# A change to a kernel

A Trainium2 kernel in raw Bass. Each change is traced through the code before it is run; then its result is given, and at the end why.

## The inputs

From the reference program:

~~~python
kernel_name = 'mk_seq_preln_d1_jaxref_r8_e69fda'
_drawn_inputs = setup_inputs
def setup_inputs(seed: int=0):
    np.random.seed(seed)
    _w = jnp.asarray
    def _L0_attn_setup():
        import jax, jax.numpy as jnp
        import numpy as np
        B, S, D_IN, D_OUT = (4, 256, 256, 256)
        key = jax.random.key(seed)
        k1, k2, k3, k4 = jax.random.split(key, 4)
        x = jax.random.normal(k1, (B, S, D_IN), dtype=jnp.float32)
        scale = 1.0 / np.sqrt(D_IN)
        Wq = jax.random.normal(k2, (D_IN, D_OUT), dtype=jnp.float32) * scale
        Wk = jax.random.normal(k3, (D_IN, D_OUT), dtype=jnp.float32) * scale
        Wv = jax.random.normal(k4, (D_IN, D_OUT), dtype=jnp.float32) * scale
        return {'x': x, 'Wq': Wq, 'Wk': Wk, 'Wv': Wv}
    _L0_attn_in = _L0_attn_setup()
    def _L0_ffn_setup():
        import jax, jax.numpy as jnp
        import numpy as np
        B, S, H = (4, 128, 256)
        E = 16
        K = 2
        I = 128
        N_SHARED = 2
        I_SHARED = I * N_SHARED
        RATIO = 0.1
        EPS = 1e-09
        def _swiglu(x, wg, wu, wd):
            return jax.nn.silu(x @ wg) * (x @ wu) @ wd
        key = jax.random.key(seed)
        ks = jax.random.split(key, 9)
        scale = 0.02
        x = jax.random.normal(ks[0], (B, S, H), dtype=jnp.float32)
        centroids = jax.random.normal(ks[1], (E, H), dtype=jnp.float32)
        gate_bias = jnp.zeros((E,), dtype=jnp.float32)
        wg_s = jax.random.normal(ks[2], (H, I_SHARED), dtype=jnp.float32) * scale
        wu_s = jax.random.normal(ks[3], (H, I_SHARED), dtype=jnp.float32) * scale
        wd_s = jax.random.normal(ks[4], (I_SHARED, H), dtype=jnp.float32) * scale
        wg = jax.random.normal(ks[5], (E, H, I), dtype=jnp.float32) * scale
        wu = jax.random.normal(ks[6], (E, H, I), dtype=jnp.float32) * scale
        wd = jax.random.normal(ks[7], (E, I, H), dtype=jnp.float32) * scale
        return {'x': x, 'centroids': centroids, 'gate_bias': gate_bias, 'wg_s': wg_s, 'wu_s': wu_s, 'wd_s': wd_s, 'wg': wg, 'wu': wu, 'wd': wd}
    _L0_ffn_in = _L0_ffn_setup()
    _d = {'L0_attn_x': _L0_attn_in['x'], 'L0_attn_Wq': _L0_attn_in['Wq'], 'L0_attn_Wk': _L0_attn_in['Wk'], 'L0_attn_Wv': _L0_attn_in['Wv'], 'L0_ffn_centroids': _L0_ffn_in['centroids'], 'L0_ffn_gate_bias': _L0_ffn_in['gate_bias'], 'L0_ffn_wg_s': _L0_ffn_in['wg_s'], 'L0_ffn_wu_s': _L0_ffn_in['wu_s'], 'L0_ffn_wd_s': _L0_ffn_in['wd_s'], 'L0_ffn_wg': _L0_ffn_in['wg'], 'L0_ffn_wu': _L0_ffn_in['wu'], 'L0_ffn_wd': _L0_ffn_in['wd']}
    _x0 = _d['L0_attn_x']
    _d['L0_attn_x'] = jax.random.normal(jax.random.fold_in(jax.random.key(seed), 1), (4, 512, 256), dtype=_x0.dtype)
    del _x0
    return _d
def setup_inputs(seed=0):
    import zlib
    import numpy as np
    out = dict(_drawn_inputs(seed))
    spreads = {'L0_ffn_gate_bias': (0.0, 0.8)}
    factors = {'L0_ffn_centroids': 8.0,
     'L0_ffn_wg_s': 8.0,
     'L0_ffn_wu_s': 8.0,
     'L0_ffn_wd_s': 8.0,
     'L0_ffn_wg': 6.837,
     'L0_ffn_wu': 6.769,
     'L0_ffn_wd': 6.769}
    for name, (base, spread) in spreads.items():
        noise = np.random.default_rng([zlib.crc32(name.encode()), seed]).standard_normal(out[name].shape)
        drawn = base * np.exp(spread * noise) if base else spread * noise
        out[name] = jnp.asarray(drawn.astype(out[name].dtype))
    for name, factor in factors.items():
        out[name] = (out[name] * factor).astype(out[name].dtype)
    return out
~~~

## The kernel

This version passes the check below. Parts that the changes do not touch are left out, as marked.

~~~python
from contextlib import ExitStack
import concourse.bass as bass
from concourse import mybir
P = 128
ALU = mybir.AluOpType
ACT = mybir.ActivationFunctionType
AX = mybir.AxisListType.X
F32 = mybir.dt.float32
F32R = mybir.dt.float32r
BF16 = mybir.dt.bfloat16
U32 = mybir.dt.uint32
I32 = mybir.dt.int32
LEAST_LOGIT = -87.0
LN_EPS = 1e-5
GATE_EPS = 1e-9
SHARED_RATIO = 0.1
MASKED = -1e30
RING = 8
ID_BITS = 4
IDS = 8
def block_causal_attention_and_moe(
    nc: bass.Bass, x, Wq, Wk, Wv, centroids, gate_bias, wg_s, wu_s, wd_s, wg, wu, wd, out
):
    B, S, D = x.shape
    E, _, I = wg.shape
    TILES = B * S // P
    BT = S // P
    KC = D // P
    HALVES = wg_s.shape[1] // I
    assert D == 256 and I == P and BT == 4 and E == 16 and HALVES == 2
    SCALE = float(D) ** -0.5
    EXPERT_TILES = 2 * TILES + E
    GROUPS = EXPERT_TILES // RING
    WORDS = EXPERT_TILES // IDS
    LIST_TILES = TILES + 1
    IDLE_TILES = EXPERT_TILES - 2 * TILES
    LIST_ROWS = LIST_TILES * P
    ROW = D + 2
    WE = KC * 2 * I + D
    CT = 2
    CHUNKS = TILES // CT
    RESULTS = 2 * TILES * P
    expert_rows = nc.dram_tensor("expert_rows", (E * LIST_ROWS + IDLE_TILES * P, ROW), F32, kind="Internal").ap()
    expert_out = nc.dram_tensor("expert_out", (RESULTS, D), F32, kind="Internal").ap()
    ctx = ExitStack()
    with ctx:
        def sb(name, shape, dt=F32):
            return ctx.enter_context(nc.sbuf_tensor(name, shape, dt))
        def sem(name):
            return ctx.enter_context(nc.semaphore(name))
# ... lines 51 to 58 left out
        ident = sb("ident", [P, P])
# ... lines 60 to 67 left out
        cen_hi = sb("cen_hi", [P, KC, E], F32R)
        cen_lo = sb("cen_lo", [P, KC, E], F32R)
# ... lines 70 to 82 left out
        logit = sb("logit", [P, BT, E])
# ... lines 84 to 107 left out
        with ExitStack() as attention:
            def asb(name, shape, dt=F32):
                return attention.enter_context(nc.sbuf_tensor(name, shape, dt))
            xn = asb("xn", [P, BT, D])
            x2 = asb("x2", [P, BT, D])
            probs = asb("probs", [P, 2, S])
            wqkT = x2[:].rearrange("p (w c) n -> p w c n", w=2)
            xT_hi = asb("xT_hi", [P, KC, S], F32R)
            xT_lo = asb("xT_lo", [P, KC, S], F32R)
            qT_hi = asb("qT_hi", [P, KC, S], F32R)
            qT_lo = asb("qT_lo", [P, KC, S], F32R)
            v_hi = asb("v_hi", [P, BT, D], F32R)
            v_lo = asb("v_lo", [P, BT, D], F32R)
            pT_hi = asb("pT_hi", [P, 2, S], F32R)
            pT_lo = asb("pT_lo", [P, 2, S], F32R)
            x2T_hi, x2T_lo = pT_hi, pT_lo
            hs_hi = asb("hs_hi", [P, HALVES, S], F32R)
            hs_lo = asb("hs_lo", [P, HALVES, S], F32R)
            hs = asb("hs", [P, HALVES, S])
            wqk_raw = probs[:].rearrange("p w (c n) -> p w c n", c=KC)
        template = sb("template", [P, ROW])
        cnt = sb("cnt", [P, E])
        cnt_i = sb("cnt_i", [P, E], I32)
        tiles_f = sb("tiles_f", [P, E])
        ends = sb("ends", [P, E])
        gap = sb("gap", [P, E])
        pad_at = sb("pad_at", [P, E], U32)
        past = sb("past", [1, EXPERT_TILES, E])
        skipped = sb("skipped", [1, EXPERT_TILES, E])
# ... lines 137 to 155 left out
        bank = ctx.enter_context(nc.psum_tensor("bank", [P, 8, 512], F32))
# ... lines 157 to 160 left out
        c_step = sem("c_step")
# ... lines 162 to 168 left out
        ln1_done = sem("ln1_done")
        ln2_stats = sem("ln2_stats"); ln2_mv = sem("ln2_mv"); ln2_ve = sem("ln2_ve"); ln2_rstd = sem("ln2_rstd")
        ln2_done = sem("ln2_done")
        rows_copied = sem("rows_copied"); rows_named = sem("rows_named")
        rows_free = sem("rows_free")
        pe_xT = sem("pe_xT"); a_xT = sem("a_xT"); d_xT = sem("d_xT")
        pe_qT = sem("pe_qT"); a_qT = sem("a_qT"); d_qT = sem("d_qT")
        pe_v = sem("pe_v"); a_v = sem("a_v"); d_v = sem("d_v")
        pe_s = sem("pe_s"); d_max = sem("d_max"); d_nbias = sem("d_nbias"); a_exp = sem("a_exp")
        pe_pT = sem("pe_pT"); a_pT = sem("a_pT"); d_pT = sem("d_pT")
        pe_o = sem("pe_o"); d_rinv = sem("d_rinv"); d_o = sem("d_o")
        pe_x2T = sem("pe_x2T"); a_x2T = sem("a_x2T"); d_x2T = sem("d_x2T")
        pe_logit = sem("pe_logit"); d_logit = sem("d_logit"); a_en = sem("a_en")
        apart = sem("apart")
        r_step = sem("r_step")
        ROUTE_STEPS = 14
        sum_step = sem("sum_step"); sum_done = sem("sum_done")
        hot_done = sem("hot_done"); ranks = sem("ranks"); ranks_read = sem("ranks_read")
        slots_done = sem("slots_done"); weights_done = sem("weights_done")
        pads_done = sem("pads_done"); template_made = sem("template_made"); padded = sem("padded"); tiles_done = sem("tiles_done"); words_done = sem("words_done")
        sent = sem("sent")
        pe_g = sem("pe_g"); pe_u = sem("pe_u"); a_gs = sem("a_gs"); d_hs = sem("d_hs")
        a_hs = sem("a_hs"); hs_split = sem("hs_split"); pe_down = sem("pe_down"); d_shared = sem("d_shared")
        ld_t = [sem(f"ld_t{k}") for k in range(RING)]
        pe_t = sem("pe_t"); a_t = sem("a_t"); d_t = sem("d_t"); d_dest = sem("d_dest")
# ... lines 194 to 203 left out
        def need(eng, s, v):
            if not isinstance(v, int) or v > 0:
                eng.wait_ge(s, v)
        def wait_apart(eng, s, v):
            eng.wait_ge(s, v)
            if not isinstance(v, int):
                eng.sem_inc(apart, 1)
        def over_batches(eng, body, after=None):
            body(0, first=True, last=False)
            with eng.Fori(1, B - 1) as b:
                body(b, first=False, last=False)
            body(B - 1, first=False, last=True)
        position = [0]
        def pipelined(eng, stages, begin=None):
            def group(q, first, last, extra=0):
                if begin:
# ... lines 220 to 237 left out
            group(GROUPS - 1, False, True, extra=2)
        def split3(pe, acc, hi, lo, rhi, rlo, first, last):
            pe.matmul(acc, lo, rhi, start=first, stop=False)
            pe.matmul(acc, hi, rlo, start=False, stop=False)
            return pe.matmul(acc, hi, rhi, start=False, stop=last)
        SP_LISTS = 9
        def pad_lists(eng, first, end):
            eng.wait_ge(template_made, 1)
            eng.wait_ge(pads_done, 1)
            for e in range(first, end):
                row = eng.value_load(pad_at[0:1, e:e + 1], min_val=0, max_val=E * LIST_ROWS - P)
                eng.dma_start(expert_rows[bass.ds(row, P), :], template[:]).then_inc(padded, 16)
        STAT_TILES = [range(0, BT), range(BT, TILES - BT), range(TILES - BT, TILES)]
        block = ctx.enter_context(nc.Block())
        @block.sync
        def _(sp):
# ... lines 254 to 260 left out
            def gate_up(k, half):
                return w_raw[:, k, 0:KC * 2 * I].rearrange("p (c n) -> p c n", c=KC)[:, :, half * I:(half + 1) * I]
            for k in range(HALVES):
                for half, w in enumerate((wg_s, wu_s)):
                    sp.dma_start(gate_up(k, half), w[:, k * I:(k + 1) * I].rearrange("(c p) i -> p c i", p=P)).then_inc(ld_w[k], 16)
                sp.dma_start(w_raw[:, k, KC * 2 * I:WE], wd_s[k * I:(k + 1) * I, :]).then_inc(ld_w[k], 16)
            sp.dma_start(bias_all[:], gate_bias.rearrange("(a e) -> a e", a=1).broadcast_to([P, E])).then_inc(ld_bias, 16)
            sp.wait_ge(consts, 1)
            sp.dma_start(expert_rows[E * LIST_ROWS:, :].rearrange("(j p) r -> p j r", p=P),
                         padding.unsqueeze(1).broadcast_to([P, IDLE_TILES, ROW])).then_inc(filled, 16)
            with sp.Fori(0, E // 2) as m:
                for k in range(2):
# ... lines 273 to 278 left out
            def load_tile(q, k):
                if not isinstance(q, int):
                    wait_apart(sp, d_dest, 2 * (RING * (q - 1) + k + 1))
                    wait_apart(sp, pe_t, RING * (q - 1) + k + 1)
                row = sp.value_load(tile_at[0:1, bass.ds(RING * q + k, 1)], min_val=0, max_val=E * LIST_ROWS + IDLE_TILES * P - P)
                sp.dma_start(ring[:, k, :], expert_rows[bass.ds(row, P), :]).then_inc(ld_t[k], 16)
# ... lines 285 to 301 left out
        def _(pool):
            g = nc.gpsimd
            done = [0]
            def step(ins):
                done[0] += 1
                ins.then_inc(c_step, 1)
                pool.wait_ge(c_step, done[0])
            def make_padding(rows_):
                step(g.memset(rows_, 0.0))
                step(g.iota(rows_[:, D:D + 1].bitcast(U32), pattern=[[0, 1]], base=RESULTS, channel_multiplier=1))
# ... lines 312 to 332 left out
            def rsqrt(nth, tiles, mean_var, plus_eps, rs, mv_ready, added, ready):
                n = tiles.stop - tiles.start
                wait_apart(pool, mv_ready, nth + 1)
                g.tensor_scalar(plus_eps[:, tiles], mean_var[:, tiles, 1], LN_EPS, None, ALU.add).then_inc(added, 1)
                wait_apart(pool, added, nth + 1)
                g.tensor_tensor(rs[:, tiles], plus_eps[:, tiles], minus_half[:, 0:n], ALU.pow).then_inc(ready, 1)
            def weights_lo(s, e, k):
                wait_apart(pool, w_hi_done, s + 1)
                g.tensor_tensor(w_lo[:, bass.ds(e, 1), :], w_raw[:, k:k + 1, :], w_hi[:, bass.ds(e, 1), :].bitcast(F32),
                                ALU.subtract).then_inc(w_lo_done, 1)
            def shared_lo(b):
                for half in range(HALVES):
                    wait_apart(pool, a_hs, HALVES * b + half + 1)
                    g.tensor_tensor(hs_lo[:, half, :], hs[:, half, :], hs_hi[:, half, :].bitcast(F32),
                                    ALU.subtract).then_inc(hs_split, 1)
            def send_rows(b):
                pool.wait_ge(filled, 16)
                wait_apart(pool, weights_done, b + 1)
                g.tensor_copy(rows[:, :, :, D].bitcast(U32), result_row[:]).then_inc(rows_named, 1)
                g.tensor_copy(rows[:, :, :, D + 1], weight[:]).then_inc(rows_named, 1)
                wait_apart(pool, rows_named, 3 * b + 2)
                g.tensor_scalar(result_row[:], result_row[:], float(2 * BT * P), None, ALU.add).then_inc(rows_named, 1)
                wait_apart(pool, rows_named, 3 * b + 3)
                wait_apart(pool, rows_copied, 2 * (b + 1))
                wait_apart(pool, slots_done, b + 1)
                for c in range(2):
                    for t in range(BT):
                        g.indirect_dma_start(expert_rows, bass.IndirectOffsetOnAxis(slot_u[:, c, t:t + 1], 0),
                                             rows[:, c, t, :], None).then_inc(sent, 16)
            def free_rows(b):
                pool.wait_ge(sent, 16 * 2 * BT * (b + 1))
                pool.sem_inc(rows_free, 1)
            pool.sem_inc(rows_free, 1)
            for nth, tiles in enumerate(STAT_TILES):
                rsqrt(nth, slice(tiles.start, tiles.stop), mv1, veps1, rstd1, ln1_mv, ln1_ve, ln1_rstd)
            for n in range(HALVES):
                weights_lo(n, E + n, n)
            def batch(b, first, last):
                weights_lo(HALVES + BT * b, BT * b, 0)
                if not first:
                    shared_lo(b - 1)
                for n in range(1, BT - 1):
                    weights_lo(HALVES + BT * b + n, BT * b + n, n % 2)
                rsqrt(b, slice(0, BT), mv2, veps2, rstd2, ln2_mv, ln2_ve, ln2_rstd)
                weights_lo(HALVES + BT * b + BT - 1, BT * b + BT - 1, (BT - 1) % 2)
                if not first:
                    send_rows(b - 1)
                    free_rows(b - 1)
            over_batches(pool, batch)
            pool.wait_ge(pe_xT, KC * B)
            step(g.memset(template[:], 0.0))
            g.iota(template[:, D:D + 1].bitcast(U32), pattern=[[0, 1]], base=RESULTS, channel_multiplier=1).then_inc(template_made, 1)
            send_rows(B - 1)
            def scatter_results(q, k):
                wait_apart(pool, a_y, RING * q + k + 1)
                g.indirect_dma_start(expert_out, bass.IndirectOffsetOnAxis(dest[:, k:k + 1], 0),
                                     y_sb[:, k, :], None, bounds_check=RESULTS - 1, oob_is_err=False).then_inc(sc_y[k], 16)
            with pool.Fori(0, GROUPS) as q:
                for k in range(RING):
                    scatter_results(q, k)
        @block.scalar
        def _(act):
            a = nc.scalar
            def weights_hi(s, e, k, nth):
                act.wait_ge(ld_w[k], 48 * (nth + 1))
                a.activation(w_hi[:, bass.ds(e, 1), :], w_raw[:, k:k + 1, :], ACT.Copy).then_inc(w_hi_done, 1)
            act.wait_ge(ld_wv, 16)
            a.activation(wv_hi[:], wv_raw, ACT.Copy).then_inc(wv_done, 1)
            for n in range(2):
                act.wait_ge(wT_done, n + 1)
                a.activation(wqkT[:, n].rearrange("p c n -> p (c n)"), bank[:, n, :], ACT.Copy).then_inc(wT_copied, 1)
            def transposed(b, made, mine, hi, at, freed, freed_at, chunks=range(KC)):
                need(act, freed, freed_at)
                for c in chunks:
                    act.wait_ge(made, KC * b + c + 1)
                    a.activation(hi[:, c, :], bank[:, at + c, :], ACT.Copy).then_inc(mine, 1)
            def gates(b):
                act.wait_ge(d_logit, 2 * (b + 1))
                a.activation(en[:], logit[:], ACT.Exp, scale=-1.0).then_inc(a_en, 1)
            def copy_rows(b):
                act.wait_ge(filled, 16)
                wait_apart(act, rows_free, b + 1)
                wait_apart(act, ln2_done, BT * (b + 1))
                for c in range(2):
                    a.activation(rows[:, c, :, 0:D], x2[:], ACT.Copy).then_inc(rows_copied, 1)
            def shared_silu(b):
                for half in range(HALVES):
                    act.wait_ge(pe_g, HALVES * b + half + 1)
                    a.activation(hs[:, half, :], bank[:, half, :], ACT.Silu).then_inc(a_gs, 1)
            def shared_hi(b):
                for half in range(HALVES):
                    act.wait_ge(d_hs, HALVES * b + half + 1)
                    a.activation(hs_hi[:, half, :], hs[:, half, :], ACT.Copy).then_inc(a_hs, 1)
            def batch(b, first, last):
                need(act, pe_o, BT * b)
                for n in range(2):
                    act.wait_ge(pe_v, 2 * b + n + 1)
                    a.activation(v_hi[:, 2 * n:2 * n + 2, :].rearrange("p t d -> p (t d)"), bank[:, n, :],
                                 ACT.Copy).then_inc(a_v, 1)
                for m in range(KC):
                    act.wait_ge(pe_qT, KC * b + m + 1)
                    a.activation(qT_hi[:, m, :], bank[:, 2 + m, :], ACT.Copy).then_inc(a_qT, 1)
                if not first:
                    transposed(b - 1, pe_x2T, a_x2T, x2T_hi, 4, pe_o, BT * b)
                weights_hi(HALVES + BT * b, BT * b, 0, 2 * b + 1)
                def exps(n):
                    i, cols = BT - 1 - n, (BT - n) * P
                    act.wait_ge(d_nbias, BT * b + n + 1)
                    need(act, pe_pT, BT * b + max(n - 1, 0))
                    a.activation(probs[:, n % 2, 0:cols], bank[:, 6 + n % 2, 0:cols], ACT.Exp, bias=nbias[:, i:i + 1],
                                 scale=SCALE, accum_out=rsum[:, i:i + 1]).then_inc(a_exp, 1)
                def probsT(n):
                    cols = (BT - n) * P
                    act.wait_ge(pe_pT, BT * b + n + 1)
                    need(act, pe_o, BT * b + max(n - 1, 0))
                    a.activation(pT_hi[:, n % 2, 0:cols], bank[:, n % 2, 0:cols], ACT.Copy).then_inc(a_pT, 1)
                exps(0)
                exps(1)
                if not first:
                    gates(b - 1)
                weights_hi(HALVES + BT * b + 1, BT * b + 1, 1, 2 * b + 1)
                if not first:
                    shared_silu(b - 1)
                probsT(0)
                exps(2)
                if not first:
                    shared_hi(b - 1)
                probsT(1)
                exps(3)
                weights_hi(HALVES + BT * b + 2, BT * b + 2, 0, 2 * b + 2)
                probsT(2)
                if not last:
                    transposed(b + 1, pe_xT, a_xT, xT_hi, 6, pe_s, BT * (b + 1), [0])
                probsT(3)
                if not last:
                    transposed(b + 1, pe_xT, a_xT, xT_hi, 6, pe_s, BT * (b + 1), [1])
                if not first:
                    copy_rows(b - 1)
                weights_hi(HALVES + BT * b + 3, BT * b + 3, 1, 2 * b + 2)
            transposed(0, pe_xT, a_xT, xT_hi, 6, None, 0)
            act.wait_ge(a_done, 1)
            a.activation(a_hi[:].rearrange("p c n -> p (c n)"), bank[:, 2, :], ACT.Copy).then_inc(a_hi_done, 1)
            act.wait_ge(cenT, 1)
            a.activation(cen_hi[:], bank[:, 3, 0:KC * E].rearrange("p (c e) -> p c e", c=KC),
                         ACT.Copy).then_inc(cen_hi_done, 1)
            for n in range(HALVES):
                weights_hi(n, E + n, n, 0)
            over_batches(act, batch)
            transposed(B - 1, pe_x2T, a_x2T, x2T_hi, 6, pe_o, BT * B)
            gates(B - 1)
            shared_silu(B - 1)
            copy_rows(B - 1)
            shared_hi(B - 1)
            pad_lists(act, SP_LISTS, E)
            def tile_hi(q, k):
                J = RING * q + k
                act.wait_ge(pe_t, J + 1)
                a.activation(gT_hi[:, k % 4, :], bank[:, k % 2, 0:D], ACT.Copy).then_inc(a_t, 1)
            def silu(q, k):
                J = RING * q + k
                act.wait_ge(pe_gu, J + 1)
                a.activation(sg[:, k % 2, :], bank[:, 2 + k % 2, 0:I], ACT.Silu).then_inc(a_silu, 1)
            def hidden_hi(q, k):
                J = RING * q + k
                act.wait_ge(pe_hT, J + 1)
                a.activation(hT_hi[:, k % 2, :], bank[:, 4 + k % 2, 0:P], ACT.Copy).then_inc(a_hT, 1)
            def keep_results(q, k):
                J = RING * q + k
                act.wait_ge(pe_y, J + 1)
                if not isinstance(q, int) or q > 0:
                    act.wait_ge(sc_y[k], 16 * q)
                a.activation(y_sb[:, k, :], bank[:, 6 + k % 2, 0:D], ACT.Copy, scale=gate[:, k:k + 1]).then_inc(a_y, 1)
            pipelined(act, [(2, tile_hi), (0, silu), (-1, hidden_hi), (-2, keep_results)])
            for n in range(CHUNKS):
# ... lines 507 to 509 left out
        def _(dve):
            v = nc.vector
            def res_tile(b, t):
                return res[:, bass.ds(BT * b + t, 1), :].rearrange("p a d -> p (a d)") if not isinstance(b, int) \
                    else res[:, BT * b + t, :]
            def stats_of_inputs(tiles):
                for t in tiles:
                    v.bn_stats(stats1[:, t, :], res[:, t, :]).then_inc(ln1_stats, 1)
                dve.wait_ge(ln1_stats, tiles[-1] + 1)
                for t in tiles:
                    ins = v.bn_aggr(mv1[:, t, :], stats1[:, t, :])
                ins.then_inc(ln1_mv, 1)
            def normalized_input(b):
                dve.wait_ge(ln1_rstd, 1 if isinstance(b, int) and b == 0 else len(STAT_TILES))
                need(dve, pe_xT, KC * b)
                for t in range(BT):
                    at = BT * b + t
                    one = slice(at, at + 1) if isinstance(b, int) else bass.ds(at, 1)
                    v.tensor_scalar(xn[:, t, :], res_tile(b, t), mv1[:, one, 0], rstd1[:, one],
                                    ALU.subtract, ALU.mult).then_inc(ln1_done, 1)
            def batch_stats(b):
                wait_apart(dve, ln2_stats, BT * (b + 1))
                for t in range(BT):
                    ins = v.bn_aggr(mv2[:, t, :], stats2[:, t, :])
                ins.then_inc(ln2_mv, 1)
            def normalized(b):
                dve.wait_ge(ln2_rstd, b + 1)
                for t in range(BT):
                    v.tensor_scalar(x2[:, t, :], res_tile(b, t), mv2[:, t, 0:1], rstd2[:, t:t + 1],
                                    ALU.subtract, ALU.mult).then_inc(ln2_done, 1)
            def sub(dst, src, hi):
                return v.tensor_tensor(dst, src, hi.bitcast(F32), ALU.subtract)
            def transposed(b, his, mine, lo, hi, at, freed, freed_at, chunks=range(KC)):
                need(dve, freed, freed_at)
                for c in chunks:
                    dve.wait_ge(his, KC * b + c + 1)
                    sub(lo[:, c, :], bank[:, at + c, :], hi[:, c, :]).then_inc(mine, 1)
# ... lines 547 to 557 left out
            dve.wait_ge(cen_hi_done, 1)
            sub(cen_lo[:], bank[:, 3, 0:KC * E].rearrange("p (c e) -> p c e", c=KC), cen_hi[:]).then_inc(cen_done, 1)
            dve.wait_ge(ld_x[B - 1], 16)
            stats_of_inputs(STAT_TILES[2])
            n_step = [0]
            def step(ins):
                n_step[0] += 1
                ins.then_inc(r_step, 1)
                wait_apart(dve, r_step, step_base[0] + n_step[0])
            step_base = [0]
            def over_e(ap):
                return ap.unsqueeze(3).broadcast_to([P, 2, BT, E])
            def both_experts(ap):
                return ap.unsqueeze(1).broadcast_to([P, 2, BT, E])
            def choose(b):
                step_base[0], n_step[0] = ROUTE_STEPS * b, 0
                if isinstance(b, int) and b == 0:
                    dve.wait_ge(ld_bias, 16)
                wait_apart(dve, a_en, b + 1)
                step(v.tensor_scalar(en[:], en[:], 1.0, None, ALU.add))
                step(v.reciprocal(aff[:], en[:]))
                step(v.tensor_tensor(biased[:], aff[:], bias_all[:].unsqueeze(1).broadcast_to([P, BT, E]), ALU.add))
                for t in range(BT):
                    ins = v.max(top8[:, t, :], biased[:, t, :])
                step(ins)
                for t in range(BT):
                    ins = v.max_index(top8_at[:, t, :], top8[:, t, :], biased[:, t, :])
                step(ins)
                step(v.tensor_copy(top_at[:].rearrange("p c t -> p t c"), top8_at[:, :, 0:2]))
                step(v.tensor_tensor(hot[:], iota_f[:, 0:E].unsqueeze(1).unsqueeze(1).broadcast_to([P, 2, BT, E]),
                                     over_e(top_at[:]), ALU.is_equal))
                v.tensor_tensor(hot_b[:, 0:BT], hot[:, 0], hot[:, 1], ALU.add).then_inc(hot_done, 1)
            def take_ranks(b, at=5):
                wait_apart(dve, ranks, b + 1)
                v.tensor_tensor(pos[:], bank[:, at, 0:BT * E].rearrange("p (t e) -> p t e", t=BT),
                                list_at[:].unsqueeze(1).broadcast_to([P, BT, E]), ALU.add).then_inc(ranks_read, 1)
            def weigh(b):
                step(v.tensor_tensor(picked[:], hot[:], both_experts(aff[:]), ALU.mult))
                step(v.tensor_reduce(taff[:], picked[:], AX, ALU.add))
                step(v.tensor_tensor(tsum[:], taff[:, 0], taff[:, 1], ALU.add))
                step(v.tensor_scalar(tsum[:], tsum[:], GATE_EPS, None, ALU.add))
                step(v.reciprocal(tsum[:], tsum[:]))
                wait_apart(dve, rows_free, b + 1)
                v.tensor_tensor(weight[:], taff[:], tsum[:].unsqueeze(1).broadcast_to([P, 2, BT]), ALU.mult).then_inc(weights_done, 1)
            def place(b):
                wait_apart(dve, ranks_read, b + 1)
                v.tensor_reduce(in_batch[:], hot_b[:, 0:BT].rearrange("p t e -> p e t"), AX, ALU.add).then_inc(sum_step, 1)
                step(v.tensor_tensor(picked[:], hot[:], both_experts(pos[:]), ALU.mult))
                wait_apart(dve, sum_step, b + 1)
                v.tensor_tensor(hot_sum[:], hot_sum[:], in_batch[:], ALU.add).then_inc(sum_done, 1)
                step(v.tensor_reduce(slot_f[:], picked[:], AX, ALU.add))
                v.tensor_copy(slot_u[:], slot_f[:]).then_inc(slots_done, 1)
                assert n_step[0] == ROUTE_STEPS
            def shared_hidden(b, *halves):
                for half in halves:
                    dve.wait_ge(a_gs, HALVES * b + half + 1)
                    dve.wait_ge(pe_u, HALVES * b + half + 1)
                    v.tensor_tensor(hs[:, half, :], hs[:, half, :], bank[:, 4 + half, :], ALU.mult).then_inc(d_hs, 1)
            def add_shared(b):
                for n in range(2):
                    wait_apart(dve, pe_down, 2 * b + n + 1)
                    r = res[:, bass.ds(BT * b + 2 * n, 2), :].rearrange("p t d -> p (t d)")
                    v.scalar_tensor_tensor(out=r, in0=bank[:, 4 + n, :], scalar=SHARED_RATIO, in1=r,
                                           op0=ALU.mult, op1=ALU.add).then_inc(d_shared, 1)
            def clamped(b, at=4):
                for n in range(2):
                    dve.wait_ge(pe_logit, 2 * b + n + 1)
                    v.tensor_scalar(logit[:, 2 * n:2 * n + 2, :],
                                    bank[:, at + n, :].rearrange("p (t n) -> p t n", t=2)[:, :, 0:E],
                                    LEAST_LOGIT, None, ALU.max).then_inc(d_logit, 1)
            def batch(b, first, last):
                need(dve, pe_o, BT * b)
                for n in range(2):
                    dve.wait_ge(a_v, 2 * b + n + 1)
                    sub(v_lo[:, 2 * n:2 * n + 2, :].rearrange("p t d -> p (t d)"), bank[:, n, :],
                        v_hi[:, 2 * n:2 * n + 2, :].rearrange("p t d -> p (t d)")).then_inc(d_v, 1)
                if not first:
                    normalized(b - 1)
                for m in range(KC):
                    dve.wait_ge(a_qT, KC * b + m + 1)
                    sub(qT_lo[:, m, :], bank[:, 2 + m, :], qT_hi[:, m, :]).then_inc(d_qT, 1)
                if not first:
                    transposed(b - 1, a_x2T, d_x2T, x2T_lo, x2T_hi, 4, pe_o, BT * b)
                def row_max(n):
                    i = BT - 1 - n
                    dve.wait_ge(pe_s, BT * b + n + 1)
                    v.reduce_max(smax[:, i:i + 1], bank[:, 6 + n % 2, 0:(i + 1) * P], AX).then_inc(d_max, 1)
                    dve.wait_ge(d_max, BT * b + n + 1)
                    v.tensor_scalar(nbias[:, i:i + 1], smax[:, i:i + 1], -SCALE, None, ALU.mult).then_inc(d_nbias, 1)
                def probsT(n):
                    cols = (BT - n) * P
                    dve.wait_ge(a_pT, BT * b + n + 1)
                    need(dve, pe_o, BT * b + max(n - 1, 0))
                    sub(pT_lo[:, n % 2, 0:cols], bank[:, n % 2, 0:cols], pT_hi[:, n % 2, 0:cols]).then_inc(d_pT, 1)
                def attended(n):
                    i = BT - 1 - n
                    dve.wait_ge(a_exp, BT * b + n + 1)
                    v.reciprocal(rinv[:, i:i + 1], rsum[:, i:i + 1]).then_inc(d_rinv, 1)
                    dve.wait_ge(d_rinv, BT * b + n + 1)
                    dve.wait_ge(pe_o, BT * b + n + 1)
                    r = res_tile(b, i)
                    v.scalar_tensor_tensor(out=r, in0=bank[:, 2 + n % 2, 0:D], scalar=rinv[:, i:i + 1], in1=r,
                                           op0=ALU.mult, op1=ALU.add).then_inc(d_o, 1)
                def attended_stats(n):
                    wait_apart(dve, d_o, BT * b + n + 1)
                    v.bn_stats(stats2[:, BT - 1 - n, :], res_tile(b, BT - 1 - n)).then_inc(ln2_stats, 1)
# ... lines 664 to 693 left out
                attended_stats(2)
                attended(3)
                attended_stats(3)
                batch_stats(b)
                if not first and not last:
                    place(b - 1)
                    add_shared(b - 1)
            over_batches(dve, batch)
            dve.wait_ge(rows_copied, 2 * (B - 1))
            normalized(B - 1)
            transposed(B - 1, a_x2T, d_x2T, x2T_lo, x2T_hi, 6, pe_o, BT * B)
            add_shared(B - 2)
            clamped(B - 1, 2)
            choose(B - 1)
            weigh(B - 1)
            take_ranks(B - 1, 3)
            count = bank[:, 3, BT * E:(BT + 1) * E]
            v.tensor_tensor(pad_at[:], count, list_at[:], ALU.add).then_inc(pads_done, 1)
            v.tensor_scalar(cnt[:], count, float(P - 1), None, ALU.add).then_inc(ranks_read, 1)
            place(B - 1)
            shared_hidden(B - 1, *range(HALVES))
            for half in range(HALVES):
                dve.wait_ge(a_hs, HALVES * (B - 1) + half + 1)
                sub(hs_lo[:, half, :], hs[:, half, :], hs_hi[:, half, :]).then_inc(hs_split, 1)
            step_base[0], n_step[0] = ROUTE_STEPS * B, 0
            dve.wait_ge(ranks_read, B + 1)
            dve.wait_ge(hs_split, HALVES * B)
            step(v.tensor_copy(cnt_i[:], cnt[:]))
            step(v.tensor_scalar(cnt_i[:], cnt_i[:], P.bit_length() - 1, None, ALU.arith_shift_right))
            step(v.tensor_copy(tiles_f[:], cnt_i[:]))
            step(v.tensor_tensor_scan(ends[:], ones_e[:], tiles_f[:], 0.0, ALU.mult, ALU.add))
            step(v.tensor_scalar(gap[:], tiles_f[:], -1.0, float(LIST_TILES), ALU.mult, ALU.add))
            step(v.tensor_tensor(past[:], ends[0:1, :].unsqueeze(1).broadcast_to([1, EXPERT_TILES, E]),
                                 iota_f[0:1, :].unsqueeze(2).broadcast_to([1, EXPERT_TILES, E]), ALU.is_le))
            step(v.tensor_tensor(skipped[:], past[:], gap[0:1, :].unsqueeze(1).broadcast_to([1, EXPERT_TILES, E]), ALU.mult))
            step(v.tensor_reduce(tile_f[:], skipped[:], AX, ALU.add))
            step(v.tensor_tensor(tile_f[:], tile_f[:], iota_f[0:1, :], ALU.add))
# ... lines 731 to 746 left out
            def tile_lo(q, k):
                J = RING * q + k
                dve.wait_ge(a_t, J + 1)
                sub(gT_lo[:, k % 4, :], bank[:, k % 2, 0:D], gT_hi[:, k % 4, :]).then_inc(d_t, 1)
            def tile_lo_and_gate(q, k):
                tile_lo(q, k)
                need(dve, sc_y[k], 16 * q)
                v.tensor_copy(dest[:, k:k + 1], ring[:, k, D:D + 1].bitcast(U32)).then_inc(d_dest, 1)
                v.tensor_copy(gate[:, k:k + 1], ring[:, k, D + 1:D + 2]).then_inc(d_dest, 1)
            def hidden(q, k):
                J = RING * q + k
                dve.wait_ge(a_silu, J + 1)
                v.tensor_tensor(h[:, k % 2, :], sg[:, k % 2, :], bank[:, 2 + k % 2, I:2 * I], ALU.mult).then_inc(d_h, 1)
            def hidden_lo(q, k):
                J = RING * q + k
                dve.wait_ge(a_hT, J + 1)
                sub(hT_lo[:, k % 2, :], bank[:, 4 + k % 2, 0:P], hT_hi[:, k % 2, :]).then_inc(d_hT, 1)
# ... lines 764 to 771 left out
        def _(pe):
            def transpose_rows(src, c, to, made):
                for t in range(BT):
                    ins = pe.transpose(bank[:, to, t * P:(t + 1) * P], src[:, t, c * P:(c + 1) * P], ident[:])
                ins.then_inc(made, 1)
            pe.wait_ge(ld_wqk, 32)
            pe.wait_ge(consts, 1)
            for n in range(2):
                for c in range(KC):
                    for r in range(KC):
                        ins = pe.transpose(bank[:, n, c * D + r * P:c * D + (r + 1) * P],
                                           wqk_raw[:, n, r, c * P:(c + 1) * P], ident[:])
                ins.then_inc(wT_done, 1)
            pe.wait_ge(ln1_done, BT)
            for c in range(KC):
                transpose_rows(xn, c, 6 + c, pe_xT)
            pe.wait_ge(ld_cen, 16)
            for c in range(KC):
                ins = pe.transpose(bank[:, 3, c * E:(c + 1) * E], cen_raw[:, c * P:(c + 1) * P], ident[0:E, 0:E])
            ins.then_inc(cenT, 1)
            pe.wait_ge(wT_copied, 2)
            for r in range(KC):
                for c in range(KC):
                    ins = pe.matmul(bank[:, 2, r * D:(r + 1) * D], wqkT[:, 0, c, r * P:(r + 1) * P], wqkT[:, 1, c, :],
                                    start=(c == 0), stop=(c == KC - 1))
            ins.then_inc(a_done, 1)
            pe.wait_ge(wv_done, 2)
            def wide(cen):
                return cen.unsqueeze(1).broadcast_to([P, D // E, E])
            def logits(b, to=4):
                pe.wait_ge(d_x2T, KC * (b + 1))
                for n in range(2):
                    for t in (2 * n, 2 * n + 1):
                        for c in range(KC):
                            at = slice(t * P, (t + 1) * P)
                            ins = split3(pe, bank[:, to + n, t % 2 * D:(t % 2 + 1) * D], x2T_hi[:, c, at], x2T_lo[:, c, at],
                                         wide(cen_hi[:, c, :]), wide(cen_lo[:, c, :]), c == 0, c == KC - 1)
                    ins.then_inc(pe_logit, 1)
            def shared_in(b, part, to, made, halves=range(HALVES)):
                for half in halves:
                    for c in range(KC):
                        at = slice((2 * c + part) * I, (2 * c + part + 1) * I)
                        ins = split3(pe, bank[:, to + half, :], w_hi[:, E + half, at], w_lo[:, E + half, at],
                                     x2T_hi[:, c, :], x2T_lo[:, c, :], c == 0, c == KC - 1)
                    ins.then_inc(made, 1)
            def shared_down(b, parts=range(2)):
                pe.wait_ge(hs_split, HALVES * (b + 1))
                at = slice(KC * 2 * I, WE)
                for n in parts:
                    if n == 1:
                        pe.wait_ge(ranks_read, b + 1)
                    for t in (2 * n, 2 * n + 1):
                        for half in range(HALVES):
                            own = slice(t * P, (t + 1) * P)
                            ins = split3(pe, bank[:, 4 + n, t % 2 * D:(t % 2 + 1) * D], hs_hi[:, half, own], hs_lo[:, half, own],
                                         w_hi[:, E + half, at], w_lo[:, E + half, at], half == 0, half == HALVES - 1)
                    ins.then_inc(pe_down, 1)
            def rank(b, ranked, of_bank):
                pe.wait_ge(hot_done, b + 1)
                pe.wait_ge(*of_bank)
                ranked = ranked[:, 0:(BT + 1) * E]
                pe.matmul(ranked, before_b[:], hot_b[:].rearrange("p t e -> p (t e)"), start=True, stop=False)
                for t in range(BT):
                    pe.matmul(ranked[:, (t + 1) * E:].rearrange("p (t e) -> p t e", e=E), ones_b[:],
                              hot_b[:, t:t + 1, :].broadcast_to([P, BT - t, E]), start=False, stop=False)
                pe.matmul(ranked.rearrange("p (t e) -> p t e", e=E), ones_b[:],
                          hot_sum[:].unsqueeze(1).broadcast_to([P, BT + 1, E]), start=False, stop=True).then_inc(ranks, 1)
            def batch(b, first, last):
                pe.wait_ge(d_xT, KC * (b + 1))
# ... lines 841 to 858 left out
                if not first:
                    pe.wait_ge(ln2_done, BT * b)
                    for c in range(KC):
                        transpose_rows(x2, c, 4 + c, pe_x2T)
                def scores(n):
                    i = BT - 1 - n
                    need(pe, a_exp, BT * b + max(n - 1, 0))
                    s = bank[:, 6 + n % 2, :]
                    cols = max((i + 1) * P, 2 * P)
                    at = slice(i * P, (i + 1) * P)
                    for m in range(KC):
                        split3(pe, s[:, 0:cols], qT_hi[:, m, at], qT_lo[:, m, at], xT_hi[:, m, 0:cols],
                               xT_lo[:, m, 0:cols], m == 0, False)
                    pe.matmul(s[:, at], ident_b[:], mask_b[:], start=False, stop=True).then_inc(pe_s, 1)
                def probsT(n):
                    pe.wait_ge(a_exp, BT * b + n + 1)
                    if n > 1:
                        pe.wait_ge(d_pT, BT * b + n - 1)
                    for kb in range(BT - n):
                        at = slice(kb * P, (kb + 1) * P)
                        ins = pe.transpose(bank[:, n % 2, at], probs[:, n % 2, at], ident[:])
                    ins.then_inc(pe_pT, 1)
                def attend(n):
                    pe.wait_ge(d_pT, BT * b + n + 1)
                    if n > 1:
                        pe.wait_ge(d_o, BT * b + n - 1)
                    for kb in range(BT - n):
                        at = slice(kb * P, (kb + 1) * P)
                        ins = split3(pe, bank[:, 2 + n % 2, 0:D], pT_hi[:, n % 2, at], pT_lo[:, n % 2, at],
                                     v_hi[:, kb, :], v_lo[:, kb, :], kb == 0, kb == BT - 1 - n)
                    ins.then_inc(pe_o, 1)
                pe.wait_ge(d_qT, KC * (b + 1))
                scores(0)
                scores(1)
                if not first:
                    logits(b - 1)
                pe.wait_ge(d_v, 2 * (b + 1))
                if not first:
                    shared_in(b - 1, 0, 0, pe_g)
                    pe.wait_ge(d_logit, 2 * b)
                    shared_in(b - 1, 1, 4, pe_u)
                    pe.wait_ge(a_gs, HALVES * b)
                probsT(0)
                scores(2)
                attend(0)
                probsT(1)
                scores(3)
                if not first:
                    rank(b - 1, bank[:, 5], (d_hs, HALVES * b))
                attend(1)
                probsT(2)
                if not last:
                    pe.wait_ge(ln1_done, BT * (b + 2))
                    transpose_rows(xn, 0, 6, pe_xT)
                attend(2)
                probsT(3)
                if not last:
                    transpose_rows(xn, 1, 7, pe_xT)
                attend(3)
                if not first and not last:
                    shared_down(b - 1)
            over_batches(pe, batch)
            shared_down(B - 2, [0])
            pe.wait_ge(ln2_done, BT * B)
            for c in range(KC):
                transpose_rows(x2, c, 6 + c, pe_x2T)
            shared_down(B - 2, [1])
            pe.wait_ge(d_o, BT * B)
            logits(B - 1, 2)
            pe.wait_ge(d_pT, BT * B)
            shared_in(B - 1, 0, 0, pe_g)
            pe.wait_ge(d_shared, 2 * (B - 1))
            shared_in(B - 1, 1, 4, pe_u, [0])
            rank(B - 1, bank[:, 3], (d_logit, 2 * B))
            shared_in(B - 1, 1, 4, pe_u, [1])
            shared_down(B - 1)
            def transpose_tile(q, k):
                J = RING * q + k
                pe.wait_ge(ld_t[k], 16 * (q + 1))
                for c in range(KC):
                    ins = pe.transpose(bank[:, k % 2, c * P:(c + 1) * P], ring[:, k, c * P:(c + 1) * P], ident[:])
                ins.then_inc(pe_t, 1)
            def weights_of(e, at):
                if isinstance(e, int):
                    return w_hi[:, e, at], w_lo[:, e, at]
                return w_hi[:, bass.ds(e, 1), at], w_lo[:, bass.ds(e, 1), at]
            def await_tile(q, k):
                pe.wait_ge(d_t, RING * q + k + 1)
            def await_hidden(q, k):
                pe.wait_ge(d_hT, RING * q + k + 1)
            def gate_up(q, k, e, beside):
                for c in range(KC):
                    at = slice(c * P, (c + 1) * P)
                    rhi, rlo = weights_of(e, slice(c * 2 * I, (c + 1) * 2 * I))
                    ins = split3(pe, bank[:, 2 + k % 2, 0:2 * I], gT_hi[:, k % 4, at], gT_lo[:, k % 4, at], rhi, rlo,
                                 c == 0, c == KC - 1)
                    if c == 0:
                        beside()
                ins.then_inc(pe_gu, 1)
            def hidden_T(q, k):
                J = RING * q + k
                pe.wait_ge(d_h, J + 1)
                pe.transpose(bank[:, 4 + k % 2, 0:P], h[:, k % 2, :], ident[:]).then_inc(pe_hT, 1)
            def down(q, k, e):
                rhi, rlo = weights_of(e, slice(KC * 2 * I, WE))
                split3(pe, bank[:, 6 + k % 2, 0:D], hT_hi[:, k % 2, :], hT_lo[:, k % 2, :], rhi, rlo, True, True)\
                    .then_inc(pe_y, 1)
# ... lines 966 to 973 left out
            def take_expert(j):
                experts[j] = pe.snap((packed[j >= 0] >> (ID_BITS * (j % IDS))) & (E - 1), min_val=0, max_val=E - 1)
            def begin_group(q):
                packed[True] = pe.snap(words[1])
                if not isinstance(q, int) or q > 0:
                    packed[False] = pe.snap(words[0])
                    take_expert(-2)
                    take_expert(-1)
                take_expert(0)
            def routed_gate_up(q, k):
                def beside():
                    if k + 1 < RING:
                        take_expert(k + 1)
                    elif q is not GROUPS - 1:
                        for n in range(GROUPS):
                            pe.reg_mov(words[n], words[n + 1])
                gate_up(q, k, experts[k], beside)
            def routed_down(q, k):
                down(q, k, experts[position[0]])
            pipelined(pe, [(0, await_tile), (2, transpose_tile), (0, routed_gate_up), (-2, await_hidden), (-1, hidden_T),
                           (-2, routed_down)], begin_group)
_INS = ['L0_attn_x', 'L0_attn_Wq', 'L0_attn_Wk', 'L0_attn_Wv', 'L0_ffn_centroids', 'L0_ffn_gate_bias', 'L0_ffn_wg_s',
        'L0_ffn_wu_s', 'L0_ffn_wd_s', 'L0_ffn_wg', 'L0_ffn_wu', 'L0_ffn_wd']
_OUTS = [((4, 512, 256), 'float32')]
def kernel(**inputs):
# ... lines 999 to 1004 left out
    for name in _INS:
        a = _np.ascontiguousarray(inputs[name])
        arrays[f"in_{name}_dram"] = a
        args.append(nc.dram_tensor(f"in_{name}_dram", a.shape, _mybir.dt.from_np(a.dtype), kind="ExternalInput").ap())
    for i, (shape, dtype) in enumerate(_OUTS):
        dt = _mybir.dt.from_np(_np.dtype(dtype))
        args.append(nc.dram_tensor(f"out_{i}_dram", shape, dt, kind="ExternalOutput").ap())
# ... lines 1012 to 1016 left out
~~~

## The check

Each version is built for the chip and then run in the instruction-level simulator with its race detector on. The run must end, and the outputs must be finite and agree with the reference within bounds. A version can fail by a data race, a semaphore race, a deadlock, NaN or inf, wrong values, a read of memory that it has not written, or a refusal by the build. The simulator fills memory that was never written with NaN and refuses most reads of bytes that still belong to an earlier tile.

## Change 1, to the kernel above

~~~diff
--- before.py
+++ after.py
@@ -121,6 +121,7 @@
             pT_hi = asb("pT_hi", [P, 2, S], F32R)
             pT_lo = asb("pT_lo", [P, 2, S], F32R)
             x2T_hi, x2T_lo = pT_hi, pT_lo
+            logit_T = xn[0:E, 0:2, :].rearrange("p t d -> p (t d)")
             hs_hi = asb("hs_hi", [P, HALVES, S], F32R)
             hs_lo = asb("hs_lo", [P, HALVES, S], F32R)
             hs = asb("hs", [P, HALVES, S])
@@ -178,7 +179,7 @@
         pe_pT = sem("pe_pT"); a_pT = sem("a_pT"); d_pT = sem("d_pT")
         pe_o = sem("pe_o"); d_rinv = sem("d_rinv"); d_o = sem("d_o")
         pe_x2T = sem("pe_x2T"); a_x2T = sem("a_x2T"); d_x2T = sem("d_x2T")
-        pe_logit = sem("pe_logit"); d_logit = sem("d_logit"); a_en = sem("a_en")
+        pe_logit_T = sem("pe_logit_T"); a_logit_T = sem("a_logit_T"); pe_logit = sem("pe_logit"); d_logit = sem("d_logit"); a_en = sem("a_en")
         apart = sem("apart")
         r_step = sem("r_step")
         ROUTE_STEPS = 14
@@ -406,8 +407,11 @@
                 for c in chunks:
                     act.wait_ge(made, KC * b + c + 1)
                     a.activation(hi[:, c, :], bank[:, at + c, :], ACT.Copy).then_inc(mine, 1)
+            def copy_logits(b, at=4):
+                act.wait_ge(pe_logit_T, b + 1)
+                a.activation(logit_T, bank[0:E, at, :], ACT.Copy).then_inc(a_logit_T, 1)
             def gates(b):
-                act.wait_ge(d_logit, 2 * (b + 1))
+                act.wait_ge(d_logit, b + 1)
                 a.activation(en[:], logit[:], ACT.Exp, scale=-1.0).then_inc(a_en, 1)
             def copy_rows(b):
                 act.wait_ge(filled, 16)
@@ -446,6 +450,8 @@
                     act.wait_ge(pe_pT, BT * b + n + 1)
                     need(act, pe_o, BT * b + max(n - 1, 0))
                     a.activation(pT_hi[:, n % 2, 0:cols], bank[:, n % 2, 0:cols], ACT.Copy).then_inc(a_pT, 1)
+                if not first:
+                    copy_logits(b - 1)
                 exps(0)
                 exps(1)
                 if not first:
@@ -479,6 +485,7 @@
                 weights_hi(n, E + n, n, 0)
             over_batches(act, batch)
             transposed(B - 1, pe_x2T, a_x2T, x2T_hi, 6, pe_o, BT * B)
+            copy_logits(B - 1, 2)
             gates(B - 1)
             shared_silu(B - 1)
             copy_rows(B - 1)
@@ -619,12 +626,10 @@
                     r = res[:, bass.ds(BT * b + 2 * n, 2), :].rearrange("p t d -> p (t d)")
                     v.scalar_tensor_tensor(out=r, in0=bank[:, 4 + n, :], scalar=SHARED_RATIO, in1=r,
                                            op0=ALU.mult, op1=ALU.add).then_inc(d_shared, 1)
-            def clamped(b, at=4):
-                for n in range(2):
-                    dve.wait_ge(pe_logit, 2 * b + n + 1)
-                    v.tensor_scalar(logit[:, 2 * n:2 * n + 2, :],
-                                    bank[:, at + n, :].rearrange("p (t n) -> p t n", t=2)[:, :, 0:E],
-                                    LEAST_LOGIT, None, ALU.max).then_inc(d_logit, 1)
+            def clamped(b, at=5):
+                dve.wait_ge(pe_logit, b + 1)
+                v.tensor_scalar(logit[:], bank[:, at, 0:BT * E].rearrange("p (t e) -> p t e", t=BT),
+                                LEAST_LOGIT, None, ALU.max).then_inc(d_logit, 1)
             def batch(b, first, last):
                 need(dve, pe_o, BT * b)
                 for n in range(2):
@@ -703,7 +708,7 @@
             normalized(B - 1)
             transposed(B - 1, a_x2T, d_x2T, x2T_lo, x2T_hi, 6, pe_o, BT * B)
             add_shared(B - 2)
-            clamped(B - 1, 2)
+            clamped(B - 1, 3)
             choose(B - 1)
             weigh(B - 1)
             take_ranks(B - 1, 3)
@@ -796,17 +801,17 @@
                                     start=(c == 0), stop=(c == KC - 1))
             ins.then_inc(a_done, 1)
             pe.wait_ge(wv_done, 2)
-            def wide(cen):
-                return cen.unsqueeze(1).broadcast_to([P, D // E, E])
-            def logits(b, to=4):
+            def logits_T(b, to=4):
                 pe.wait_ge(d_x2T, KC * (b + 1))
-                for n in range(2):
-                    for t in (2 * n, 2 * n + 1):
-                        for c in range(KC):
-                            at = slice(t * P, (t + 1) * P)
-                            ins = split3(pe, bank[:, to + n, t % 2 * D:(t % 2 + 1) * D], x2T_hi[:, c, at], x2T_lo[:, c, at],
-                                         wide(cen_hi[:, c, :]), wide(cen_lo[:, c, :]), c == 0, c == KC - 1)
-                    ins.then_inc(pe_logit, 1)
+                for c in range(KC):
+                    ins = split3(pe, bank[0:E, to, :], cen_hi[:, c, :], cen_lo[:, c, :], x2T_hi[:, c, :], x2T_lo[:, c, :],
+                                 c == 0, c == KC - 1)
+                ins.then_inc(pe_logit_T, 1)
+            def logits(b, to=5):
+                pe.wait_ge(a_logit_T, b + 1)
+                for t in range(BT):
+                    ins = pe.transpose(bank[:, to, t * E:(t + 1) * E], logit_T[:, t * P:(t + 1) * P], ident[0:E, 0:E])
+                ins.then_inc(pe_logit, 1)
             def shared_in(b, part, to, made, halves=range(HALVES)):
                 for half in halves:
                     for c in range(KC):
@@ -888,14 +893,16 @@
                                      v_hi[:, kb, :], v_lo[:, kb, :], kb == 0, kb == BT - 1 - n)
                     ins.then_inc(pe_o, 1)
                 pe.wait_ge(d_qT, KC * (b + 1))
+                if not first:
+                    logits_T(b - 1)
                 scores(0)
+                if not first:
+                    logits(b - 1)
                 scores(1)
-                if not first:
-                    logits(b - 1)
                 pe.wait_ge(d_v, 2 * (b + 1))
                 if not first:
                     shared_in(b - 1, 0, 0, pe_g)
-                    pe.wait_ge(d_logit, 2 * b)
+                    pe.wait_ge(d_logit, b)
                     shared_in(b - 1, 1, 4, pe_u)
                     pe.wait_ge(a_gs, HALVES * b)
                 probsT(0)
@@ -924,12 +931,14 @@
                 transpose_rows(x2, c, 6 + c, pe_x2T)
             shared_down(B - 2, [1])
             pe.wait_ge(d_o, BT * B)
-            logits(B - 1, 2)
+            logits_T(B - 1, 2)
             pe.wait_ge(d_pT, BT * B)
-            shared_in(B - 1, 0, 0, pe_g)
+            shared_in(B - 1, 0, 0, pe_g, [0])
+            logits(B - 1, 3)
+            shared_in(B - 1, 0, 0, pe_g, [1])
             pe.wait_ge(d_shared, 2 * (B - 1))
             shared_in(B - 1, 1, 4, pe_u, [0])
-            rank(B - 1, bank[:, 3], (d_logit, 2 * B))
+            rank(B - 1, bank[:, 3], (d_logit, B))
             shared_in(B - 1, 1, 4, pe_u, [1])
             shared_down(B - 1)
             def transpose_tile(q, k):
~~~

### Trace

1. The hunks in order, with B=4, BT=4, KC=2, E=16, S=512, D=256.
   - Buffers: `logit_T` names `xn[0:E, 0:2, :]`, partitions 0-15, bytes 0-2047 of `xn`.
   - Semaphores: `pe_logit_T` and `a_logit_T` are added.
   - ACT: `copy_logits` reads `bank[0:E, at, :]` and writes `logit_T`; `gates` now waits `d_logit` for b+1. Calls are added before `exps(0)` and in the tail (bank 2).
   - DVE: `clamped` makes one read, of bank 5 (tail: bank 3), with one increment.
   - PE: `logits_T` has the centroids stationary, and `logits` makes four transposes. They sit around `scores(0)`, and in the tail use banks 2 and 3. The `d_logit` waits become b and B.

2. Are the new matmuls legal and right? `split3` gets `cen_hi[:, c, :]` [128,16] as stationary and `x2T_hi[:, c, :]` [128,512] as moving. The output `bank[0:E, to, :]` is 16 partitions by 512 fp32, exactly one 2 KiB bank. Contraction runs over the 128 rows of chunk c, with start at c=0 and stop at c=1, so the result is logits transposed, [E,S]. hi and lo pair up as before, both F32R. This is sound.

3. Are the transposes legal? The input `logit_T[:, t*P:(t+1)*P]` is [16,128] fp32, the identity is [16,16], and the output is [128,16] at columns 16t to 16t+15. Four of them fill columns 0-63 of one bank, and none accumulates, so clearing written-bits costs nothing. `clamped` reads `bank[:, at, 0:BT * E]` viewed as [P,4,16], the layout of `logit`. Every column read was written.

4. Semaphore counts. `pe_logit_T` rises by 1 per batch and `copy_logits(b)` waits b+1. `a_logit_T` rises by 1 and `logits(b)` waits b+1. `pe_logit` rises by 1 and `clamped(b)` waits b+1. `d_logit` rises by 1 and `gates(b)` waits b+1; PE in batch b waits b, for batch b-1; rank in the tail waits 4 = B. First trip b=1: all need 1. Tail: all need 4. The counts agree.

5. Bank use in a middle trip, b=2. `transpose_rows(x2, c, 4 + c, ...)` fills 4 and 5; ACT and DVE read them, and DVE's `d_x2T` reaches 4. `logits_T(1)` waits 4, then writes bank 4. ACT reads bank 4 and increments `a_logit_T`; PE waits 2, then writes bank 5. DVE reads it after `pe_logit` 2. `shared_in(1, 1, 4, pe_u)` waits `d_logit` 2, which follows both reads. The banks are ordered.

6. Could ACT's earlier wait close a cycle? ACT's `copy_logits(b-1)` needs PE's `logits_T`, which needs `d_qT` and `d_x2T`. DVE gives these once ACT has given `a_qT` and `a_x2T`, both issued earlier on ACT. The `weights_hi` between waits on loads only. PE's `logits` then needs only that ACT copy, which stands before `exps(0)`. No cycle shows.

7. Tail banks. `logits_T(B-1, 2)` follows `pe.wait_ge(d_o, BT * B)`, so the attended reads of banks 2 and 3 are over. `logits(B-1, 3)` writes bank 3 after the same wait; `rank` in bank 3 waits `d_logit` 4. In the tail, `shared_in(..., pe_g, [0])` increments `pe_g` once and `[1]` once, so `shared_silu` still sees 8. ACT runs `copy_logits(B-1, 2)` before `shared_silu`, while PE needs `a_logit_T` before half 1. Sound.

8. Now the memory of `logit_T` inside the loop. Who last used those bytes when `copy_logits(b-1)` writes in batch b? PE read `xn` for batch b in batch b-1, and ACT's `transposed(b, pe_xT, ...)` waited on `pe_xT` for both chunks. That direction is ordered. The next `normalized_input(b+1)` writes `xn` on DVE; its own wait is only `need(dve, pe_xT, KC * b)`, so safety rests on its standing after `clamped(b-1)` in DVE order. Its place in `batch` is in a left-out part and is not guessed. Reuse of `logit_T` by the next copy is ordered, since `gates(b-1)` on ACT waits for `d_logit`, hence for the transposes.

9. Does anything else live in those bytes? `xn` is the first allocation in `with ExitStack() as attention`. That stack closes before `template = sb("template", [P, ROW])`, which is the first allocation after it. A tensor is deallocated when its context exits, so `template` takes the freed space where `xn` starts: 258 × 4 = 1032 bytes on all 128 partitions. Pool's lines agree: right before `step(g.memset(template[:], 0.0))` stands `pool.wait_ge(pe_xT, KC * B)`, which is a wait for the last PE read of `xn`. `logit_T` covers bytes 0-2047 on partitions 0-15, so the overlap is bytes 0-1031 on partitions 0-15.

10. Is that Pool wait still enough? `pe_xT` reaches 8 = KC*B when PE finishes `transpose_rows(xn, 1, 7, pe_xT)` in batch 2. After that, `logit_T` is still written for batch 2 (in batch 3) and batch 3 (in the tail), and read by PE each time.
   - Batch 2's use: Pool's last batch ends with `send_rows(2)`, which waits `weights_done` 3. That follows `clamped(2)`, and so the copy and the transposes. Ordered.
   - Batch 3's use: `copy_logits(3, 2)` runs after `transposed(B - 1, ...)` on ACT, and `logits(3, 3)` on PE. Pool before the memset has waited for `ln2_mv` 4, `w_hi_done`, `rows_named`, `rows_copied` 6, `slots_done` 3 and `sent` for 3 batches. None of these is incremented after the batch-3 copy or transposes.

11. Could the opposite order hold, memset before copy? The chain into `copy_logits(3, 2)` is `pe_logit_T` 4, from `d_x2T` 8, from `ln2_done` 16, from `ln2_rstd` 4 on Pool. That increment is issued before `weights_lo`, `send_rows(2)` and the memset. DVE's `rows_copied` 6 comes from ACT. `template_made` is waited on only in `pad_lists`, on ACT after `shared_hi(B - 1)` and on the other list queue. Nothing makes ACT or PE wait for the memset or iota before touching `logit_T`. The pair is unordered both ways.

12. Consequence by timing: if the memset falls between copy and transpose, logits are zeroed; if the copy falls after it, logits sit in `template`, whose rows are sent as padding. `cnt` through `past` also overlay `xn`, but DVE writes them after `take_ranks`, hence after `pe_logit` 4, so they are ordered.

13. Weighing: arithmetic, counts, banks and waits all close. The `normalized_input` place is open but unseen. The overlap of `template` with `logit_T` in the tail is unordered on every schedule, which a race detector should report before any value is compared. The forecast is a data race between Pool's write of `template` and ACT's write or PE's read of `logit_T`.

Verdict before the run: it fails with a data race (chance of passing: 6 in 100).

### Result

The version failed with a data race.

~~~text
RaceCondition: Single-core race (core 0)
WRITE(template) without proper synchronization with prior op READ(xn) which is PE instruction #699, but this WRITE is only synchronized with PE instructions through #654.
Prior Instruction I-3303 :  PE Matmult wait:S[a_logit_T]>=4 out=[dt.float32@bank_set+1536:[[4096, 128], [1, 16]]] in=[dt.float32@ident_set:[[128, 16], [1, 16]], dt.float32@xn_set:[[1024, 16], [1, 128]]] start_tensor_calc=True stop_tensor_calc=True is_transpose=True tile_size=(32, 128) tile_position=(0, 0) 
Current Instruction I-859 :  PL Memset wait:S[pe_xT]>=8 out=[dt.float32@template_set:[[258, 128], [1, 258]]] mode=Const constant=0  update:S[c_step]++1
~~~

## Trying a fix

Step 10 found this fault: PE #699, the transpose behind `a_logit_T` 4, reads `xn` as `logit_T`, while Pool's `template` memset waits only for `pe_xT` 8, reaching PE #654. Pool has to wait for the last reader, so `pe_logit` B replaces that wait.

~~~diff
--- before.py
+++ after.py
@@ -381,5 +381,5 @@
                     free_rows(b - 1)
             over_batches(pool, batch)
-            pool.wait_ge(pe_xT, KC * B)
+            pool.wait_ge(pe_logit, B)
             step(g.memset(template[:], 0.0))
             g.iota(template[:, D:D + 1].bitcast(U32), pattern=[[0, 1]], base=RESULTS, channel_multiplier=1).then_inc(template_made, 1)
~~~

`pe_logit` reaches 4 on the last transpose of batch 3, after every PE read of `xn` and, through `a_logit_T`, after ACT's copy. No cycle shows: the following `send_rows(B - 1)` already depends on the same `clamped(B - 1)` through `weights_done`. No count or space changes. The unseen place of `normalized_input` remains the main risk, with wrong values a smaller one. Chance of passing: 88 in 100.

The patched version passed the check.

The pass confirms the missing order; the patched version was not run on a chip. The patch cures the fault and keeps the change. It gives up the overlap of the `template` fill with the last batch's logits. `logit_T` in `xn[0:E, 2:4, :]` would also avoid `template`; that placement was not run. "waits only for `pe_xT` 8, reaching PE #654" is false: Pool also waited for `ln2_mv` 4, after batch 3's attention, while `pe_xT` 8 ends in batch 2.

## Why change 1 failed

The rule, from the code: the first writer of a reused buffer must be ordered after its last reads and writes. In the original kernel the last reader was `transpose_rows(xn, 1, 7, pe_xT)` in batch 2, so `pe_xT` protected the memset.

The Trainium skill's TensorE page says matmuls complete in program order, so `pe_logit` 4 covers all tail transposes of `logit_T`.

Results on a chip could be wrong too: by the skill's architecture overview engines run in parallel and synchronize only through semaphores.

The trace in hindsight. The forecast of a data race was right, by the real cause. Steps 9 to 11 decided it.

Step 12 is too wide in "logits are zeroed": the memset covers 258 of the 512 values in each expert's row, and the iota then rewrites column 256.

Step 8 left the place of `normalized_input` open because it rests on left-out lines. The patched version keeps `logit_T` in `xn`, so its pass settles that doubt for the checker only. Two slips change nothing: in step 8, `normalized_input` also waits on `ln1_rstd`, which does not order these bytes, and in step 10, Pool's last batch ends with `free_rows(2)`, after `send_rows(2)`. No second fault showed.

To carry over. When a change gives a dead buffer a new late use, find every tensor allocated later over the same bytes, and recheck that its first writer is ordered, by a wait of its own or through other orders, after the new last reads and writes and not only after the old ones.
